# Projection results kept in four PSUM banks and read there directly by the vector engine, replacing the SBUF projection ring and its scalar-engine copies

A Trainium2 kernel in raw Bass, reviewed for correctness before it was run.

## The reference

~~~python
import numpy as np
import jax
import jax.numpy as jnp
def _softmax(x, axis=-1):
    return jax.nn.softmax(x, axis=axis)
def _gelu(x):
    return jax.nn.gelu(x, approximate=True)
def _silu(x):
    return jax.nn.silu(x)
def _sigmoid(x):
    return jax.nn.sigmoid(x)
def _layernorm(x, axis=-1, eps=1e-05):
    m = jnp.mean(x, axis=axis, keepdims=True)
    v = jnp.var(x, axis=axis, keepdims=True)
    return (x - m) / jnp.sqrt(v + eps)
def _scatter_add(tgt, idx, src, axis=0):
    return tgt.at[idx].add(src)
def _segment_sum(src, seg, n):
    return jax.ops.segment_sum(src, seg, n)
kernel_name = 'mk_rec_standalone_d1_rec_r8_58e040'
def setup_inputs(seed: int=0):
    np.random.seed(seed)
    _w = jnp.asarray
    def _rec_inputs():
        import jax
        import jax.numpy as jnp
        _rk = jax.random.key(seed)
        r_inputs_A = -0.000292821 + 1.00034 * jax.random.normal(jax.random.fold_in(_rk, 1), (2048, 32, 64), jnp.float32)
        r_inputs_B = -1.39393e-06 + 0.999914 * jax.random.normal(jax.random.fold_in(_rk, 2), (2048, 32, 64), jnp.float32)
        return (r_inputs_A, r_inputs_B)
    r_inputs_A, r_inputs_B = _rec_inputs()
    def _L0_rec_setup():
        import jax, jax.numpy as jnp
        import numpy as np
        BATCH, F, E = (256, 32, 64)
        key = jax.random.key(seed)
        kA, kB, kW = jax.random.split(key, 3)
        inputs_A = jax.random.normal(kA, (BATCH, F, E), dtype=jnp.float32)
        inputs_B = jax.random.normal(kB, (BATCH, F, E), dtype=jnp.float32)
        W = jax.random.normal(kW, (F, E, E), dtype=jnp.float32) * (1.0 / np.sqrt(E))
        return {'inputs_A': inputs_A, 'inputs_B': inputs_B, 'W': W}
    _L0_rec_all = _L0_rec_setup()
    _L0_rec_in = {k: v for k, v in _L0_rec_all.items() if k in ('W',)}
    del _L0_rec_all
    return {'r_inputs_A': r_inputs_A, 'r_inputs_B': r_inputs_B, 'L0_rec_W': _L0_rec_in['W']}
def reference(r_inputs_A, r_inputs_B, L0_rec_W):
    import jax
    import jax.numpy as jnp
    def _L0_rec_ref(inputs_A, inputs_B, W):
        import jax, jax.numpy as jnp
        import numpy as np
        BATCH, F, E = (256, 32, 64)
        proj = jnp.einsum('bfe,fde->bfd', inputs_A, W)
        B_, F_, E_ = inputs_A.shape
        p = proj[:, :, None, :] * inputs_B[:, None, :, :]
        return p.reshape(B_, F_ * F_, E_)
    y = _L0_rec_ref(r_inputs_A, r_inputs_B, L0_rec_W)
    return y
_drawn_inputs = setup_inputs
def setup_inputs(seed=0):
    import zlib
    import numpy as np
    out = dict(_drawn_inputs(seed))
    spreads = {}
    factors = {}
    for name, (base, spread) in spreads.items():
        noise = np.random.default_rng([zlib.crc32(name.encode()), seed]).standard_normal(out[name].shape)
        drawn = base * np.exp(spread * noise) if base else spread * noise
        out[name] = jnp.asarray(drawn.astype(out[name].dtype))
    for name, factor in factors.items():
        out[name] = (out[name] * factor).astype(out[name].dtype)
    return out
~~~

## The kernel before

This version passed the check below.

~~~python
import concourse.bass as bass
from concourse import mybir
from contextlib import ExitStack
def bass_field_pair_products(nc: bass.Bass, A: bass.AP, B: bass.AP, W: bass.AP, out: bass.AP):
    fp32 = mybir.dt.float32
    ALU = mybir.AluOpType
    P = 128
    BATCH, F, E = A.shape
    FE = F * E
    BLOCKS = BATCH // P
    IN_SLOTS = 2
    TRIPS = BLOCKS // IN_SLOTS
    PAIR = P // E
    PAIRS = F // PAIR
    GROUP = 4
    GROUPS = PAIRS // GROUP
    PROJ_SLOTS = 2 * GROUPS
    OUT_SLOTS = 8
    CHUNK = PAIR * FE
    a_dram = A.rearrange("(n p) f e -> n p (f e)", p=P)
    b_dram = B.rearrange("(n p) f e -> n p (f e)", p=P)
    w_dram = W.rearrange("(q s) d e -> s d q e", s=PAIR)
    out_dram = out.rearrange("(n p) (c r) e -> n c p (r e)", p=P, c=PAIRS)
    with ExitStack() as ctx:
        def sb(name, shape):
            return ctx.enter_context(nc.sbuf_tensor(name, shape, fp32))
        def pb(name, shape):
            return ctx.enter_context(nc.psum_tensor(name, shape, fp32))
        def sem(name):
            return ctx.enter_context(nc.semaphore(name))
        ident = sb("ident", [P, P])
        w_diag = sb("w_diag", [P, PAIRS, P])
        w_t = sb("w_t", [P, PAIRS, P])
        a_in = sb("a_in", [P, IN_SLOTS, FE])
        b_in = sb("b_in", [P, IN_SLOTS, FE])
        a_t = sb("a_t", [P, 2, GROUP * P])
        proj = sb("proj", [P, PROJ_SLOTS, GROUP * P])
        products = sb("products", [P, OUT_SLOTS, CHUNK])
        t_psum = [pb(f"t_psum{i}", [P, GROUP * P]) for i in range(2)]
        w_psum = [pb(f"w_psum{i}", [P, GROUP * P]) for i in range(2)]
        p_psum = [pb(f"p_psum{i}", [P, GROUP * P]) for i in range(2)]
        ident_zeroed = sem("ident_zeroed")
        ident_ready = sem("ident_ready")
        w_zeroed = sem("w_zeroed")
        w_first_loaded = sem("w_first_loaded")
        w_rest_loaded = sem("w_rest_loaded")
        a_first_loaded = sem("a_first_loaded")
        a_loaded = [sem(f"a_loaded{s}") for s in range(IN_SLOTS)]
        b_loaded = [sem(f"b_loaded{s}") for s in range(IN_SLOTS)]
        w_transposed = sem("w_transposed")
        w_copied = sem("w_copied")
        a_transposed = sem("a_transposed")
        a_copied = sem("a_copied")
        projected = sem("projected")
        proj_copied = sem("proj_copied")
        multiplied = sem("multiplied")
        stored = [sem(f"stored{s}") for s in range(OUT_SLOTS)]
        block = ctx.enter_context(nc.Block())
        @block.gpsimd
        def _(pool):
            nc.gpsimd.memset(ident[:], 0.0).then_inc(ident_zeroed, 1)
            pool.wait_ge(ident_zeroed, 1)
            nc.gpsimd.affine_select(out=ident[:], in_=ident[:], compare_op=ALU.not_equal, fill=1.0, base=0,
                                    pattern=[[-1, P]], channel_multiplier=1).then_inc(ident_ready, 1)
        @block.sync
        def _(sp):
            def load_a(n, s):
                sp.dma_start(a_in[:, s, :], a_dram[n, :, :]).then_inc(a_loaded[s], 16)
            def load_b(n, s):
                sp.dma_start(b_in[:, s, :], b_dram[n, :, :]).then_inc(b_loaded[s], 16)
            def trip(t, prefetch):
                for s in range(IN_SLOTS):
                    n = t * IN_SLOTS + s
                    for c in range(PAIRS):
                        sp.wait_ge(multiplied, n * PAIRS + (c + 1))
                        sp.dma_start(out_dram[n, c, :, :],
                                     products[:, c % OUT_SLOTS, :]).then_inc(stored[c % OUT_SLOTS], 16)
                    if prefetch:
                        sp.wait_ge(a_transposed, n * GROUPS + GROUPS)
                        load_a(n + IN_SLOTS, s)
                        load_b(n + IN_SLOTS, s)
            g0 = GROUP * P
            sp.dma_start(a_in[:, 0, 0:g0], a_dram[0, :, 0:g0]).then_inc(a_first_loaded, 16)
            load_b(0, 0)
            sp.dma_start(a_in[:, 0, g0:FE], a_dram[0, :, g0:FE]).then_inc(a_loaded[0], 16)
            for s in range(1, IN_SLOTS):
                load_a(s, s)
                load_b(s, s)
            with sp.Fori(0, TRIPS - 1) as t:
                trip(t, True)
            trip(TRIPS - 1, False)
            for s in range(OUT_SLOTS):
                sp.wait_ge(stored[s], 16 * (BLOCKS * PAIRS // OUT_SLOTS))
        @block.scalar
        def _(act):
            for lo, hi, loaded in ((0, GROUP, w_first_loaded), (GROUP, PAIRS, w_rest_loaded)):
                for s in range(PAIR):
                    act.dma_start(w_diag[s * E:(s + 1) * E, lo:hi, s * E:(s + 1) * E],
                                  w_dram[s, :, lo:hi, :]).then_inc(loaded, 16)
            def group(k, g, s, first):
                if first:
                    act.wait_ge(w_transposed, g + 1)
                    nc.scalar.copy(w_t[:, g * GROUP:(g + 1) * GROUP, :].rearrange("p q m -> p (q m)"),
                                   w_psum[g % 2][:]).then_inc(w_copied, 1)
                act.wait_ge(a_transposed, k + 1)
                if not first or g >= 2:
                    act.wait_ge(projected, k - 1)
                nc.scalar.copy(a_t[:, g % 2, :], t_psum[g % 2][:]).then_inc(a_copied, 1)
                act.wait_ge(projected, k + 1)
                if not first and not (isinstance(k, int) and k < PROJ_SLOTS):
                    act.wait_ge(multiplied, (k + 1 - PROJ_SLOTS) * GROUP)
                nc.scalar.copy(proj[:, s * GROUPS + g, :], p_psum[g % 2][:]).then_inc(proj_copied, 1)
            def trip(t, first_trip):
                for s in range(IN_SLOTS):
                    for g in range(GROUPS):
                        group((t * IN_SLOTS + s) * GROUPS + g, g, s, first_trip and s == 0)
            trip(0, True)
            with act.Fori(1, TRIPS) as t:
                trip(t, False)
        @block.tensor
        def _(pe):
            def group(k, g, s, first):
                if first:
                    if g < 2:
                        pe.wait_ge((w_first_loaded, w_rest_loaded)[g], 16 * PAIR)
                    else:
                        pe.wait_ge(w_copied, g - 1)
                    for q in range(GROUP):
                        last = nc.tensor.transpose(w_psum[g % 2][:, q * P:(q + 1) * P],
                                                   w_diag[:, g * GROUP + q, :], ident[:])
                    last.then_inc(w_transposed, 1)
                    if g < 2:
                        pe.wait_ge((a_first_loaded, a_loaded[0])[g], 16)
                if not first or g >= 2:
                    pe.wait_ge(a_copied, k - 1)
                for q in range(GROUP):
                    col = (g * GROUP + q) * P
                    last = nc.tensor.transpose(t_psum[g % 2][:, q * P:(q + 1) * P],
                                               a_in[:, s, col:col + P], ident[:])
                last.then_inc(a_transposed, 1)
                if first:
                    pe.wait_ge(w_copied, g + 1)
                pe.wait_ge(a_copied, k + 1)
                if not first or g >= 2:
                    pe.wait_ge(proj_copied, k - 1)
                for q in range(GROUP):
                    last = nc.tensor.matmul(p_psum[g % 2][:, q * P:(q + 1) * P], a_t[:, g % 2, q * P:(q + 1) * P],
                                            w_t[:, g * GROUP + q, :], start=True, stop=True)
                last.then_inc(projected, 1)
            def trip(t, first_trip):
                for s in range(IN_SLOTS):
                    if not (first_trip and s == 0):
                        pe.wait_ge(a_loaded[s], t * 16 + 16)
                    for g in range(GROUPS):
                        group((t * IN_SLOTS + s) * GROUPS + g, g, s, first_trip and s == 0)
            pe.wait_ge(ident_ready, 1)
            pe.wait_ge(w_zeroed, 2)
            trip(0, True)
            with pe.Fori(1, TRIPS) as t:
                trip(t, False)
        @block.vector
        def _(dve):
            def trip(t, first_trip):
                for s in range(IN_SLOTS):
                    n = t * IN_SLOTS + s
                    dve.wait_ge(b_loaded[s], t * 16 + 16)
                    b_all = b_in[:, s, :].rearrange("p (r f e) -> p r f e", r=1, e=E).to_broadcast([P, PAIR, F, E])
                    for c in range(PAIRS):
                        g, q = c // GROUP, c % GROUP
                        if q == 0:
                            dve.wait_ge(proj_copied, n * GROUPS + (g + 1))
                        if not (first_trip and s == 0 and c < OUT_SLOTS):
                            dve.wait_ge(stored[c % OUT_SLOTS],
                                        16 * (n * (PAIRS // OUT_SLOTS) + c // OUT_SLOTS))
                        p_pair = proj[:, s * GROUPS + g, q * P:(q + 1) * P].rearrange(
                            "p (r f e) -> p r f e", f=1, e=E).to_broadcast([P, PAIR, F, E])
                        o = products[:, c % OUT_SLOTS, :].rearrange("p (r f e) -> p r f e", f=F, e=E)
                        nc.vector.tensor_tensor(o, p_pair, b_all, ALU.mult).then_inc(multiplied, 1)
            nc.vector.memset(w_diag[0:E, :, E:P], 0.0).then_inc(w_zeroed, 1)
            nc.vector.memset(w_diag[E:P, :, 0:E], 0.0).then_inc(w_zeroed, 1)
            trip(0, True)
            with dve.Fori(1, TRIPS) as t:
                trip(t, False)
_INS = ['r_inputs_A', 'r_inputs_B', 'L0_rec_W']
def kernel(**inputs):
    import numpy as _np
    import concourse.bacc as _bacc
    from concourse import mybir as _mybir
    from concourse.bass_utils import run_bass_kernel_spmd as _run
    nc = _bacc.Bacc("TRN2", target_bir_lowering=False, num_devices=1)
    arrays, args = {}, []
    for name in _INS:
        a = _np.ascontiguousarray(inputs[name])
        arrays[f"in_{name}_dram"] = a
        args.append(nc.dram_tensor(f"in_{name}_dram", a.shape, _mybir.dt.from_np(a.dtype), kind="ExternalInput").ap())
    batch, fields, width = inputs['r_inputs_A'].shape
    args.append(nc.dram_tensor("out_0_dram", (batch, fields * fields, width), _mybir.dt.float32,
                               kind="ExternalOutput").ap())
    bass_field_pair_products(nc, *args)
    r = _run(nc, [arrays], core_ids=[0])
    return r.results[0]["out_0_dram"]
~~~

## The change

The projection of each field-pair group no longer goes from PSUM to an SBUF ring through a ScalarE copy. Each of the four groups of a batch block gets its own PSUM bank, and VectorE takes the projection straight from that bank as the broadcast operand of the product. TensorE reuses a bank once the previous block's four products from it are done. This removes one full-width ScalarE copy per group and one semaphore hop between matmul and multiply.

~~~diff
--- before.py
+++ after.py
@@ -13,9 +13,8 @@
     PAIR = P // E
     PAIRS = F // PAIR
     GROUP = 4
     GROUPS = PAIRS // GROUP
-    PROJ_SLOTS = 2 * GROUPS
     OUT_SLOTS = 8
     CHUNK = PAIR * FE
     a_dram = A.rearrange("(n p) f e -> n p (f e)", p=P)
     b_dram = B.rearrange("(n p) f e -> n p (f e)", p=P)
@@ -33,13 +32,12 @@
         w_t = sb("w_t", [P, PAIRS, P])
         a_in = sb("a_in", [P, IN_SLOTS, FE])
         b_in = sb("b_in", [P, IN_SLOTS, FE])
         a_t = sb("a_t", [P, 2, GROUP * P])
-        proj = sb("proj", [P, PROJ_SLOTS, GROUP * P])
         products = sb("products", [P, OUT_SLOTS, CHUNK])
         t_psum = [pb(f"t_psum{i}", [P, GROUP * P]) for i in range(2)]
         w_psum = [pb(f"w_psum{i}", [P, GROUP * P]) for i in range(2)]
-        p_psum = [pb(f"p_psum{i}", [P, GROUP * P]) for i in range(2)]
+        proj = [pb(f"proj{g}", [P, GROUP * P]) for g in range(GROUPS)]
         ident_zeroed = sem("ident_zeroed")
         ident_ready = sem("ident_ready")
         w_zeroed = sem("w_zeroed")
         w_first_loaded = sem("w_first_loaded")
@@ -51,9 +49,8 @@
         w_copied = sem("w_copied")
         a_transposed = sem("a_transposed")
         a_copied = sem("a_copied")
         projected = sem("projected")
-        proj_copied = sem("proj_copied")
         multiplied = sem("multiplied")
         stored = [sem(f"stored{s}") for s in range(OUT_SLOTS)]
         block = ctx.enter_context(nc.Block())
         @block.gpsimd
@@ -96,25 +93,21 @@
             for lo, hi, loaded in ((0, GROUP, w_first_loaded), (GROUP, PAIRS, w_rest_loaded)):
                 for s in range(PAIR):
                     act.dma_start(w_diag[s * E:(s + 1) * E, lo:hi, s * E:(s + 1) * E],
                                   w_dram[s, :, lo:hi, :]).then_inc(loaded, 16)
-            def group(k, g, s, first):
+            def group(k, g, first):
                 if first:
                     act.wait_ge(w_transposed, g + 1)
                     nc.scalar.copy(w_t[:, g * GROUP:(g + 1) * GROUP, :].rearrange("p q m -> p (q m)"),
                                    w_psum[g % 2][:]).then_inc(w_copied, 1)
                 act.wait_ge(a_transposed, k + 1)
                 if not first or g >= 2:
                     act.wait_ge(projected, k - 1)
                 nc.scalar.copy(a_t[:, g % 2, :], t_psum[g % 2][:]).then_inc(a_copied, 1)
-                act.wait_ge(projected, k + 1)
-                if not first and not (isinstance(k, int) and k < PROJ_SLOTS):
-                    act.wait_ge(multiplied, (k + 1 - PROJ_SLOTS) * GROUP)
-                nc.scalar.copy(proj[:, s * GROUPS + g, :], p_psum[g % 2][:]).then_inc(proj_copied, 1)
             def trip(t, first_trip):
                 for s in range(IN_SLOTS):
                     for g in range(GROUPS):
-                        group((t * IN_SLOTS + s) * GROUPS + g, g, s, first_trip and s == 0)
+                        group((t * IN_SLOTS + s) * GROUPS + g, g, first_trip and s == 0)
             trip(0, True)
             with act.Fori(1, TRIPS) as t:
                 trip(t, False)
         @block.tensor
@@ -140,12 +133,12 @@
                 last.then_inc(a_transposed, 1)
                 if first:
                     pe.wait_ge(w_copied, g + 1)
                 pe.wait_ge(a_copied, k + 1)
-                if not first or g >= 2:
-                    pe.wait_ge(proj_copied, k - 1)
+                if not first:
+                    pe.wait_ge(multiplied, (k + 1 - GROUPS) * GROUP)
                 for q in range(GROUP):
-                    last = nc.tensor.matmul(p_psum[g % 2][:, q * P:(q + 1) * P], a_t[:, g % 2, q * P:(q + 1) * P],
+                    last = nc.tensor.matmul(proj[g][:, q * P:(q + 1) * P], a_t[:, g % 2, q * P:(q + 1) * P],
                                             w_t[:, g * GROUP + q, :], start=True, stop=True)
                 last.then_inc(projected, 1)
             def trip(t, first_trip):
                 for s in range(IN_SLOTS):
@@ -167,13 +160,13 @@
                     b_all = b_in[:, s, :].rearrange("p (r f e) -> p r f e", r=1, e=E).to_broadcast([P, PAIR, F, E])
                     for c in range(PAIRS):
                         g, q = c // GROUP, c % GROUP
                         if q == 0:
-                            dve.wait_ge(proj_copied, n * GROUPS + (g + 1))
+                            dve.wait_ge(projected, n * GROUPS + (g + 1))
                         if not (first_trip and s == 0 and c < OUT_SLOTS):
                             dve.wait_ge(stored[c % OUT_SLOTS],
                                         16 * (n * (PAIRS // OUT_SLOTS) + c // OUT_SLOTS))
-                        p_pair = proj[:, s * GROUPS + g, q * P:(q + 1) * P].rearrange(
+                        p_pair = proj[g][:, q * P:(q + 1) * P].rearrange(
                             "p (r f e) -> p r f e", f=1, e=E).to_broadcast([P, PAIR, F, E])
                         o = products[:, c % OUT_SLOTS, :].rearrange("p (r f e) -> p r f e", f=F, e=E)
                         nc.vector.tensor_tensor(o, p_pair, b_all, ALU.mult).then_inc(multiplied, 1)
             nc.vector.memset(w_diag[0:E, :, E:P], 0.0).then_inc(w_zeroed, 1)
~~~

## The check

The check is the build for the chip, then a run in the instruction-level simulator with its race detector on. The run must end, and the outputs must be finite and agree with the reference within bounds. The ways it can end:

A. it passes
B. a data race: two accesses to the same memory (SBUF, PSUM or DRAM) that nothing orders, a PSUM bank conflict among them
C. a semaphore race: a wait that different increments can meet, or an increment or clear that is not ordered with a wait and can change what the wait sees
D. deadlock or hang: instructions wait on each other for ever, whether the build finds the cycle, the simulator stops, or the run times out
E. NaN or inf turns up in an output or on the way
F. wrong values: finite, but they differ from the reference by more than the check allows
G. a read of memory that was never written or still holds another tile's data, or an access out of bounds
H. the build refuses the kernel: no space, an operand or instruction that the hardware rules do not allow, or a check of the builder such as low-precision accumulation
I. the chip stops the program with an error

## The review, before the run

Constants: BLOCKS = 16, TRIPS = 8, PAIRS = 16, GROUP = GROUPS = 4, OUT_SLOTS = 8. Let k = 4n + g.

**proj banks, write then read.** PE fills `proj[g]` with four 128-column matmuls, and the last carries `last.then_inc(projected, 1)`. Matmuls complete in order, so `projected` = k+1 means all 512 columns of group k are written. DVE waits `projected, n * GROUPS + (g + 1)`, which is k+1, at q == 0. The reads for q = 1..3 follow in program order.

**proj banks, read then overwrite (least trusted place).** The removed SBUF ring held eight groups; now only four banks exist. Group k reuses the bank of group k-4, whose products are c = 4g..4g+3 of block n-1. After them `multiplied` stands at 16(n-1) + 4g + 4 = 4(k-3). PE waits `multiplied, (k + 1 - GROUPS) * GROUP`, also 4(k-3).
- k = 4 waits for 4, k = 7 for 16, and k = 63 for 240 of 256.
- `first` holds only for block 0 (k = 0..3), where the banks are fresh, so skipping the wait is right.
- Block 1 of trip 0 has `first` False and does wait.

**Bank conflicts.** Each tensor is [128, 512] fp32, one 2 KiB bank. PE can fill another group's bank while DVE reads one; the two waits above order any access to the same bank. ACT touches only `t_psum` and `w_psum`.

**PSUM space.** t 2 + w 2 + proj 4 = 8 banks, exactly the 16 KiB per partition. SBUF loses 16 KiB and stands near 181 KiB, under the usable limit.

**What ACT's dropped `projected >= k + 1` wait protected.** ACT may now run further ahead.
- Its write of `a_t[:, g % 2, :]` for group k still waits `projected, k - 1`, so the matmuls of k-2, the slot's last readers, are done. GROUPS is even, so g % 2 equals k % 2.
- `t_psum` reuse still waits `a_copied, k - 1`.
- `w_psum` reuse still waits `w_copied, g - 1`.
- `w_t` is written only in block 0, and PE waits `w_copied, g + 1` there.

**Deadlock.** PE at k now waits on products of group k-4. DVE needs `projected` for earlier groups, `b_loaded`, and `stored`. SP issues each store after `multiplied`, and prefetches after `a_transposed` = 4n+4, already reached when block n is multiplied. ACT needs only PE progress up to k-2 and the transposes of k. No edge returns to a later PE group.

**Semaphores.** `projected` is raised only by PE and `multiplied` only by DVE, both in order; added waiters do no harm. `stored`, `a_loaded` and `b_loaded` keep their old pattern, with one DMA in flight per slot semaphore before its next use. No reference to `proj_copied`, `p_psum` or `PROJ_SLOTS` remains, and ACT's `group` call matches its new signature. The loop-dependent wait has the same arithmetic form that ACT used before.

**Operand rules.** The Trainium skill's PSUM page allows a VectorE instruction one tensor input from PSUM; here in0 is PSUM and `b_all` is SBUF. The view [P, 2, 32, 64] has three free dimensions with steps 64, 0, 1, within one bank, as its SBUF predecessor did. All operands are fp32 and start at partition 0; the output is in SBUF.

**Accumulation bits.** Each matmul has start=True, stop=True on disjoint columns. A later start clears bits in the bank, not data, as the PSUM page states, and nothing accumulates. The former `p_psum` used the same pattern.

**Input and output buffers.** A reload of `a_in`/`b_in` follows `multiplied` for the whole block and `a_transposed`. `products` reuse waits for 16(2n + c // 8), the exact number of earlier stores to that slot.

**Numerics.** The old copy was fp32 to fp32, so values do not change. Every column of `proj` is written before it is read.

Chances: A 94%, B 2%, C 0.5%, D 1%, E 0.3%, F 0.5%, G 0.4%, H 1%, I 0.3%.

Forecast: A

## The result

The version passed the check.

## Why

The earlier version passed, and the loads, stores, `products` ring and weight set-up are the same lines in both. The risk therefore sits in the four new `proj` banks and in the waits that ScalarE no longer makes. Below, k = 4n + g for block n and group g.

**Write before read.** The last of a group's four matmuls carries `last.then_inc(projected, 1)`. VectorE waits `dve.wait_ge(projected, n * GROUPS + (g + 1))`, which is k + 1, before its first product of the group. The other three products follow in the same queue. A wait for one count less would let VectorE read a bank that is still being filled.

**Read before overwrite.** Group k takes the bank of group k-4. Products through that group number 4(k-3), and TensorE waits exactly that: `pe.wait_ge(multiplied, (k + 1 - GROUPS) * GROUP)`. The increment rides on each `tensor_tensor`, so it reports a finished read. With `(k - GROUPS) * GROUP`, group 4 would wait for 0 and could overwrite `proj[0]` while block 0 still reads it. That would be a data race on one PSUM bank.

**The first blocks.** The old ring had eight slots, so its wait was skipped for k < 8. The four banks are fresh only for k = 0..3, and the new guard `if not first:` skips just those. Keeping the old exemption would have left groups 4 to 7 unordered against block 0's products.

**ScalarE running ahead.** Before the change, ScalarE waited `projected, k + 1` in every group. Its later wait `act.wait_ge(projected, k - 1)` in front of the `a_t` copy was therefore already met. With the first wait gone, the second is the line that states directly that ScalarE rewrites `a_t[:, g % 2, :]` after the matmuls of k-2, its last readers. It was kept, and k - 1 is the exact count. It is not the sole guard: TensorE issues the transposes of group k after the matmuls of k-1, so `act.wait_ge(a_transposed, k + 1)` implies the same order as long as TensorE finishes in program order, which the kernel already assumes by putting one increment on the last of four matmuls.

**Progress.** TensorE at group k waits for products of group k-4. Those need `projected` up to k-3, which it has already raised, the block's B load, and stores that SP issues after earlier products. No wait in that chain needs the projection of group k itself. A wait for `(k + 1) * GROUP` would, since VectorE cannot multiply group k before TensorE projects it.

**Space and operands.** Two `t_psum`, two `w_psum` and four `proj` tensors of 2 KiB per partition fill all eight banks. One more [128, 512] fp32 tensor would not fit. The product has one PSUM input, `p_pair`, and one SBUF input, `b_all`.

**Values.** The removed copy was fp32 to fp32, and the column slices match the old ones, so the multiply receives the same numbers.

The pass shows that the program ends, is free of reported races and agrees with the reference. What each wait protects is argued from the code; the slips above are not run. Nothing shown measures whether the change is faster, nor what the shorter projection buffer, one block instead of two, costs in overlap.

## On a chip

A chip run is not shown, so timing on hardware is open. The Trainium skill's PSUM page says that two engines in one bank and quadrant at once raise an error and can spoil data; here the completion semaphores in the code keep TensorE and VectorE apart in each `proj` bank, so no such collision is expected.

## The review in hindsight

The forecast was right. The deciding step was the reuse count: group k needs 4(k-3) products finished, `(k + 1 - GROUPS) * GROUP` equals that, and `first` exempts only the four groups whose banks are fresh. The review tried this at k = 4, 7 and 63 and saw that block 1 of the peeled first trip does wait.

It also asked what the removed ScalarE wait had been protecting and closed `a_t`, `t_psum`, `w_psum` and `w_t` one by one. On `a_t` it could have gone a step further. It writes that the write "still waits `projected, k - 1`", but does not say that this wait was implied by the removed one in the old code and that `a_transposed, k + 1` still implies it, since the transposes of k follow the matmuls of k-1 on TensorE. The conclusion is not affected.

The deadlock argument is brief but sound: every wait TensorE makes on `multiplied` looks four groups back.

## What to carry to other kernels

When a buffering stage is removed, recount the reuse distance for the smaller buffer and recheck which first iterations may skip the wait, because an exemption sized for the old ring is too wide for the new one. List every ordering that the deleted wait gave by implication; a wait that looked redundant beside it may now be the only guard. When an engine starts to read a PSUM bank directly, the release for the next matmul into that bank must come from that reader's completed instructions. Count all the PSUM banks again as well.
